# A change to a kernel

A Trainium2 kernel in Tile. Each change is traced through the code before it is run; then its result is given, and at the end why.

## The reference

~~~python
import numpy as np
import jax
import jax.numpy as jnp
def _softmax(x, axis=-1):
    return jax.nn.softmax(x, axis=axis)
def _gelu(x):
    return jax.nn.gelu(x, approximate=True)
def _silu(x):
    return jax.nn.silu(x)
def _sigmoid(x):
    return jax.nn.sigmoid(x)
def _layernorm(x, axis=-1, eps=1e-05):
    m = jnp.mean(x, axis=axis, keepdims=True)
    v = jnp.var(x, axis=axis, keepdims=True)
    return (x - m) / jnp.sqrt(v + eps)
def _scatter_add(tgt, idx, src, axis=0):
    return tgt.at[idx].add(src)
def _segment_sum(src, seg, n):
    return jax.ops.segment_sum(src, seg, n)
kernel_name = 'mk_cond_resid_d1_seqx_r2_c37050'
def setup_inputs(seed: int=0):
    np.random.seed(seed)
    _w = jnp.asarray
    def _rec_inputs():
        import jax
        import jax.numpy as jnp
        _rk = jax.random.key(seed)
        x = 7.22e-05 + 1 * jax.random.normal(jax.random.fold_in(_rk, 1), (8, 512, 1024), jnp.float32)
        _lenS = 512 - jax.random.randint(jax.random.fold_in(_rk, 7), (8,), 0, max(1, 512 // 4) + 1, jnp.int32)
        _lenS2 = 512 - jax.random.randint(jax.random.fold_in(_rk, 8), (8,), 0, max(1, 512 // 4) + 1, jnp.int32)
        cond_2048 = jax.random.bernoulli(jax.random.fold_in(_rk, 11), 0.5063, (8, 1024)).astype(jnp.float32)
        return (x, cond_2048)
    x, cond_2048 = _rec_inputs()
    def _L0_cond_setup():
        import jax, jax.numpy as jnp
        import numpy as np
        NH = 8
        NEG = -1e+30
        key = jax.random.key(seed)
        k1, k2, k3, k4 = jax.random.split(key, 4)
        B, D, T = (4, 512, 1024)
        x = jax.random.normal(k1, (B, D, T), dtype=jnp.float32)
        mask = jax.random.randint(k2, (B, T), 0, 2).astype(jnp.float32)
        lim = float(np.sqrt(6.0 / (D + D)))
        Wq = jax.random.uniform(k3, (D, D), dtype=jnp.float32, minval=-lim, maxval=lim)
        Wo = jax.random.uniform(k4, (D, D), dtype=jnp.float32, minval=-lim, maxval=lim)
        return {'x': x, 'mask': mask, 'Wq': Wq, 'Wo': Wo}
    _L0_cond_all = _L0_cond_setup()
    _L0_cond_in = {k: v for k, v in _L0_cond_all.items() if k in ('Wq', 'Wo')}
    del _L0_cond_all
    return {'x': x, 'cond_2048': cond_2048, 'L0_cond_Wq': _L0_cond_in['Wq'], 'L0_cond_Wo': _L0_cond_in['Wo']}
def reference(x, cond_2048, L0_cond_Wq, L0_cond_Wo):
    import jax
    import jax.numpy as jnp
    def _L0_cond_ref(x, mask, Wq, Wo):
        import jax, jax.numpy as jnp
        import numpy as np
        NH = 8
        NEG = -1e+30
        B, D, T = x.shape
        dk = D // NH
        scale = 1.0 / jnp.sqrt(jnp.asarray(dk, x.dtype))
        xt = jnp.transpose(x, (0, 2, 1))
        q = xt @ Wq.T
        qh = q.reshape(B, T, NH, dk).transpose(0, 2, 1, 3)
        scores = scale * jnp.einsum('bhqd,bhkd->bhqk', qh, qh)
        cmask = mask[:, None, None, :]
        rmask = mask[:, None, :, None]
        logits = (scores * cmask + (1.0 - cmask) * NEG) * rmask
        attn = jax.nn.softmax(logits, axis=-1)
        ctx = jnp.einsum('bhqk,bhkd->bhqd', attn, qh)
        ctx = ctx.transpose(0, 2, 1, 3).reshape(B, T, D)
        out = ctx @ Wo.T
        return jnp.transpose(out, (0, 2, 1))
    x = x + _L0_cond_ref(x, cond_2048, L0_cond_Wq, L0_cond_Wo)
    return x
_drawn_inputs = setup_inputs
def setup_inputs(seed=0):
    import zlib
    import numpy as np
    out = dict(_drawn_inputs(seed))
    spreads = {}
    factors = {}
    for name, (base, spread) in spreads.items():
        noise = np.random.default_rng([zlib.crc32(name.encode()), seed]).standard_normal(out[name].shape)
        drawn = base * np.exp(spread * noise) if base else spread * noise
        out[name] = jnp.asarray(drawn.astype(out[name].dtype))
    for name, factor in factors.items():
        out[name] = (out[name] * factor).astype(out[name].dtype)
    return out
~~~

## The kernel

This version passes the check below. Parts that the changes do not touch are left out, as marked.

~~~python
import math
from collections import defaultdict, deque
from contextlib import ExitStack
import concourse.bass as bass
import concourse.tile as tile
from concourse import mybir
from concourse.masks import make_identity
from concourse._compat import with_exitstack
F32 = mybir.dt.float32
I32 = mybir.dt.int32
AF = mybir.ActivationFunctionType
ALU = mybir.AluOpType
AX = mybir.AxisListType
PSUM = bass.MemoryType.PSUM
DRAM = bass.MemoryType.DRAM
NH = 8
NEG = -1e30
BIG = 3.0e38
Q = 32
SHORT = 544
LONG = 576
TINY = 1e-26
@with_exitstack
def attention_of_all_tokens(ctx, tc, x, mask, out, ident, wqT, woT):
    nc = tc.nc
    B, D, T = x.shape
    P = 128
    DK = D // NH
    SCALE = 1.0 / math.sqrt(DK)
    ND = D // P
    NT = T // P
    NB = 512
    NN = T // NB
    G = NB // P
    A = P // Q
    sb = ctx.enter_context(tc.tile_pool(name="gsb", bufs=2))
    ps = ctx.enter_context(tc.tile_pool(name="gps", bufs=2, space=PSUM))
    dr = ctx.enter_context(tc.tile_pool(name="gdr", bufs=2, space=DRAM))
    def bank(name):
        return ps.tile([P, NB], F32, tag="t", name=name, bufs=4)
    xs, cqs, ncs, npens = {}, {}, {}, {}
    def load_batch(b):
        xs[b] = []
        for c in range(ND):
            xt = sb.tile([P, T], F32, tag="x", name=f"x_{b}_{c}", bufs=ND)
            nc.sync.dma_start(xt, x[b, c * P : (c + 1) * P, :])
            xs[b].append(xt)
    def load_mask(b):
        cq = sb.tile([P, NT], F32, tag="cq", name=f"cq_{b}")
        with nc.allow_non_contiguous_dma(reason="a column of the mask"):
            nc.sync.dma_start(cq, mask[b].rearrange("(t p) -> p t", p=P))
        n = sb.tile([P, NB], F32, tag="nc", name=f"nc_{b}")
# ... lines 53 to 58 left out
        npen = sb.tile([P, T], F32, tag="npen", name=f"npen_{b}")
# ... lines 60 to 63 left out
    def prep_tasks(b, pr):
        nm = f"{b}_{pr}"
        qT = sb.tile([P, T], F32, tag="qT", name=f"qT_{nm}", bufs=1)
        def project(n):
# ... lines 68 to 80 left out
            for h in range(2):
                rows = slice(h * DK, (h + 1) * DK)
                q2 = sb.tile([P, T], F32, tag="q2", name=f"q2_{nm}_{h}", bufs=3)
# ... lines 84 to 86 left out
                k2 = sb.tile([P, NB], F32, tag="k2", name=f"k2_{nm}_{h}", bufs=3)
                nc.gpsimd.tensor_tensor(k2, q2[:, 0:NB], ncs[b], ALU.mult)
                q2s[b, pr, h], k2s[b, pr, h] = q2, k2
        def values():
            v = sb.tile([P, T], F32, tag="v", name=f"v_{nm}", bufs=1)
            nc.vector.transpose(
                v.rearrange("p (j b) -> p b j", j=Q), qT.rearrange("p (b j) -> p b j", j=Q)
            )
            vds[b, pr] = dr.tile([P, T], F32, tag="vd", name=f"vd_{nm}", bufs=3)
            nc.sync.dma_start(vds[b, pr], v)
        return [lambda n=n: project(n) for n in range(NN)] + [values]
    vds = {}
    def spread(b, pr, h):
        if (b, pr) not in vds:
            return
        v4 = sb.tile([P, DK, T // Q], F32, tag="v4", name=f"v4_{b}_{pr}_{h}", bufs=2)
        for a in range(A):
            nc.sync.dma_start(
                v4[a * Q : (a + 1) * Q, :, :].rearrange("i (d j) b -> i d (j b)", d=2),
                vds[b, pr][h * DK : (h + 1) * DK, :].rearrange("(d i) n -> i d n", i=Q),
            )
        v4s[b, pr, h] = v4
    es, rs, sums, ris, tes, rbs, cTs, avs = {}, {}, {}, {}, {}, {}, {}, {}
    def scores(u):
# ... lines 111 to 113 left out
        s = ps.tile([P, T], F32, tag="s", name=f"s_{nm}")
# ... lines 115 to 123 left out
        if c == 0:
            sums[b, pr, h] = sb.tile([P, NT], F32, tag="sum", name=f"sum_{nm}")
            rs[b, pr, h] = sb.tile([P, T // Q, NT, Q], F32, tag="r", name=f"r_{nm}")
        e = sb.tile([P, T], F32, tag="e", name=f"e_{nm}", bufs=3)
        least = sb.tile([P, 1], F32, tag="least", name=f"least_{nm}", bufs=4)
# ... lines 129 to 135 left out
    def turn(u):
        b, pr, h, c = u
        nc.vector.transpose(
            rs[b, pr, h][:, :, c, :], es.pop(u).rearrange("p (b j) -> p b j", j=Q)
        )
    def invert(head):
        ris[head] = sb.tile([P, NT], F32, tag="ri", name="ri_%d_%d_%d" % head)
        nc.vector.reciprocal(ris[head], sums.pop(head))
    def shares(head):
# ... lines 145 to 149 left out
        rt = sb.tile([NT, P], F32, tag="rt", name=f"rt_{nm}")
        nc.scalar.copy(rt, pt[:NT, :P])
        row = dr.tile([NT, P], F32, tag="row", name=f"row_{nm}")
        nc.sync.dma_start(row, rt)
        if h == 0:
            rbs[b, pr] = sb.tile([P, T], F32, tag="rb", name=f"rb_{nm}", bufs=1)
# ... lines 156 to 159 left out
    def attend(head, part):
# ... lines 161 to 180 left out
        if h == 0:
            tes[b, pr] = [
                sb.tile([P, NT, A, Q], F32, tag=f"te{m}", name=f"te{m}_{nm}", bufs=1)
                for m in range(2)
            ]
            cTs[b, pr] = [
                sb.tile([P, NB], F32, tag="cT", name=f"cT_{nm}_{n}", bufs=10) for n in range(NN)
# ... lines 188 to 205 left out
        if h == 1 and pr == ND - 1:
            outs.extend(lambda ec=ec, n=n: output(b, ec, n) for n in range(NN) for ec in range(ND))
    def output(b, ec, n):
        nm = f"{b}_{ec}_{n}"
        cols = slice(n * NB, (n + 1) * NB)
        xr = sb.tile([P, NB], F32, tag="xr", name=f"xr_{nm}")
# ... lines 212 to 221 left out
        o = sb.tile([P, NB], F32, tag="o", name=f"o_{nm}")
# ... lines 223 to 228 left out
    with tc.manual_schedule():
# ... lines 230 to 236 left out
        for i in range(len(heads) + 1):
            head = heads[i] if i < len(heads) else None
            before = heads[i - 1] if i else None
            if head:
                b, pr, h = head
                if h == 0:
                    nxt = order.index((b, pr)) + 1
                    if nxt < len(order):
                        preps.extend(prep_tasks(*order[nxt]))
                elif pr == ND - 2 and b + 1 < B:
                    load_batch(b + 1)
# ... lines 248 to 270 left out
def attention_of_kept_tokens(ctx, tc, x, mask, wq, wo, out, ident, wqT, woT, verdict, flag):
    nc = tc.nc
    B, D, T = x.shape
    P = 128
    DK = D // NH
    SCALE = 1.0 / math.sqrt(DK)
    ND = D // P
    NT = T // P
    NB = 512
    NN = T // NB
    G = NB // P
    A = P // Q
    NQ = 4
    NC = -(-LONG // P)
    LAST = NC - 1
    LP = LAST * P
    W = NC * P
    assert LP < SHORT < LONG == LP + DK and DK == P // 2
    NK = KH = END = 0
    sizes, places = [], []
    heads = [slice(h * DK, (h + 1) * DK) for h in range(2)]
    def fit_to(n):
        nonlocal NK, KH, END
        NK, KH, END = n, n // 2, n - LP
        assert DK % END == 0
        sizes[:] = [P] * LAST + [END]
        places[:] = [slice(END + c * P, END + (c + 1) * P) for c in range(LAST)] + [slice(0, END)]
    sb = ctx.enter_context(tc.tile_pool(name="fsb", bufs=2))
    ps = ctx.enter_context(tc.tile_pool(name="fps", bufs=2, space=PSUM))
    dr = ctx.enter_context(tc.tile_pool(name="fdr", bufs=2, space=DRAM))
    keep = ctx.enter_context(tc.tile_pool(name="keep", bufs=1))
    quadrant = keep.tile([P, A], F32, name="quadrant")
    within = keep.tile([P, Q], F32, name="within")
    key = keep.tile([P, NC], F32, name="key")
    kept = keep.tile([P, B], F32, name="kept")
    origin = keep.tile([P, B, NT], I32, name="origin")
    placed = keep.tile([P, B, NT], F32, name="placed")
    block_origin = keep.tile([P, B, NT], I32, name="block_origin")
    pads = keep.tile([P, B, NC], F32, name="pads")
    pens = keep.tile([P, B, NC], F32, name="pens")
    blanks = keep.tile([P, B, NC], F32, name="blanks")
    low = keep.tile([P, 2, LAST], F32, name="low")
    lowest = keep.tile([P, DK], F32, name="lowest")
    sums = [keep.tile([P, 2, NC], F32, name=f"sums_{i}") for i in range(2)]
    ris = [keep.tile([P, Q], F32, name=f"ris_{i}") for i in range(2)]
    homes = [keep.tile([B * NT, P], F32, name=f"home_{i}") for i in range(2)]
    seen = {}
    ranks = dr.tile([B * NT, P], F32, name="ranks", bufs=1)
    rows_of_x = [dr.tile([T + 1, D], F32, name=f"xd_{b}", bufs=1) for b in range(B)]
    def bank(name, tag="t"):
        return ps.tile([P, NB], F32, tag=tag, name=name, bufs=2)
# ... lines 322 to 324 left out
    def load_again(b, r):
        if r == 0:
            xs[b] = []
        xs[b].append(sb.tile([P, ND, NB], F32, tag="x", name=f"xe_{b}_{r}", bufs=NN))
        nc.sync.dma_start(
            xs[b][r], x[b, :, r * NB : (r + 1) * NB].rearrange("(d p) t -> p d t", d=ND)
        )
    def load_piece(b, r, queue=None):
        features = x[b].rearrange("(a d f) t -> d a f t", a=A, d=ND)
        if r == 0:
            xs[b] = []
        xs[b].append(sb.tile([P, ND, NB], F32, tag="x", name=f"x_{b}_{r}", bufs=NN))
        for d in range(ND):
            (queue or nc.sync).dma_start(
                xs[b][r][:, d, :], features[d][..., r * NB : (r + 1) * NB]
            )
    def turn_first(i):
        r, at = divmod(i * P, NB)
        pt = bank(f"xt_0_{i}", ("t", "av")[i % 2])
        for d in range(ND):
            nc.tensor.transpose(pt[:, d * P : (d + 1) * P], xs[0][r][:, d, at : at + P], ident)
        tag = "oc" if i < NC else "xin"
        xt = sb.tile([P, D], F32, tag=tag, name=f"xt_0_{i}", bufs=NC)
        nc.scalar.copy(
            xt.rearrange("p (a d f) -> p a d f", a=A, d=ND),
            pt.rearrange("p (d a f) -> p a d f", d=ND, a=A),
        )
        nc.gpsimd.dma_start(rows_of_x[0][i * P : (i + 1) * P, :], xt)
    def mean_first():
        xbars[0] = keep.tile([P, ND, NN], F32, name="xbar_0")
        for r in range(NN):
            nc.vector.tensor_reduce(xbars[0][:, :, r], xs[0][r], axis=AX.X, op=ALU.add)
    def turn(b, i):
        n = T // NQ
        r, at = divmod(i * n, NB)
        xt = sb.tile([P, n // Q, P], F32, tag="xt", name=f"xt_{b}_{i}", bufs=2)
# ... lines 361 to 364 left out
        def store():
            for a in range(A):
                to = rows_of_x[b][i * n : (i + 1) * n, a * P : (a + 1) * P]
                nc.sync.dma_start(
                    to.rearrange("(k t) c -> t k c", t=Q), xt[a * Q : (a + 1) * Q, :, :]
                )
        stores[1].append(store)
    def end_rows(b):
        nc.gpsimd.dma_start(rows_of_x[b][T : T + 1, :], seen["zero"])
    def add_features(b, i):
        r, d = divmod(i, ND)
        if i == 0:
            xbars[b] = sb.tile([P, ND, NN], F32, tag="xbar", name=f"xbar_{b}")
        junk = sb.tile([P, NB], F32, tag="junka", name=f"junka_{b}_{i}", bufs=1)
        nc.scalar.activation(junk, xs[b][r][:, d, :], AF.Copy, accum_out=xbars[b][:, d, r : r + 1])
    def mean_of(b):
        total = sb.tile([P, ND], F32, tag="total", name=f"total_{b}")
        nc.vector.tensor_tensor(total, xbars[b][:, :, 0], xbars[b][:, :, 1], ALU.add)
        xmeans[b] = sb.tile([P, ND, A], F32, tag="mean", name=f"mean_{b}")
        nc.vector.tensor_tensor(
            xmeans[b],
            total.unsqueeze(2).to_broadcast([P, ND, A]),
            quadrant.unsqueeze(1).to_broadcast([P, ND, A]),
            ALU.mult,
        )
    def place_ranks(b):
        rank = sb.tile([P, T], F32, tag="rank", name=f"rank_{b}", bufs=1)
        found = sb.tile([P, NC], F32, tag="found", name=f"found_{b}")
        if b:
            source = sb.tile([P, NC], I32, tag="source", name=f"source_{b}")
        else:
            source = keep.tile([P, NC], I32, name="source_0")
        searches[b] = rank, found, source
    def load_ranks(b, queue=None):
        place_ranks(b)
        (queue or nc.sync).dma_start(
            searches[b][0],
            ranks[b * NT : (b + 1) * NT, :].rearrange("c p -> (c p)").partition_broadcast(P),
        )
    def search(b, i):
        rank, found, source = searches[b]
        junk = sb.tile([P, T], F32, tag="junk", name=f"junk_{b}_{i}", bufs=1)
        col = slice(i, i + 1)
        n = T - i * P
        nc.vector.tensor_scalar(
            junk[:, :n], rank[:, i * P :], key[:, col], 0.0, ALU.is_le, ALU.add, accum_out=found[:, col]
        )
        nc.vector.tensor_scalar(source[:, col], found[:, col], float(i * P), None, ALU.add)
    def gather(b, i):
        n = sizes[i]
        if i == 0:
            xins[b] = []
        xin = sb.tile([P, D], F32, tag="xin", name=f"xin_{b}_{i}", bufs=NC)
        nc.gpsimd.indirect_dma_start(
            out=xin[:n, :],
            out_offset=None,
            in_=rows_of_x[b],
            in_offset=bass.IndirectOffsetOnAxis(ap=searches[b][2][:n, i : i + 1], axis=0),
        )
        xins[b].append(xin)
    def collect(b, i, tag="t", copy=None):
        n = sizes[i]
        xin = xins[b][i]
        pt = bank(f"xc_{b}_{i}", tag)
        for d in range(ND):
            nc.tensor.transpose(
                pt[:, d * n : (d + 1) * n], xin[:n, d * P : (d + 1) * P], ident[:n, :n]
            )
        (copy or nc.vector.tensor_copy)(
            xcs[b][:, :, i * P : i * P + n],
            pt[:, : ND * n].rearrange("p (d n) -> p d n", d=ND),
        )
    def put_mean(b):
        xcs[b] = sb.tile([P, ND, NK + 1], F32, tag="xc", name=f"xc_{b}", bufs=2)
        pm = bank(f"mean_{b}")
        for d in range(ND):
            nc.tensor.matmul(
                pm[d * Q : (d + 1) * Q, :A], within, xmeans[b][:, d, :], start=True, stop=True
            )
        nc.vector.tensor_scalar(xcs[b][:, :, NK], pm[:, :A], 1.0 / T, None, ALU.mult)
    qTs, qms, vs, tops, biases, shares = {}, {}, {}, {}, {}, {}
    def project(pair, hf):
        b, pr = pair
        nm = f"{b}_{pr}"
        if hf == 0:
            qTs[pair] = sb.tile([P, W], F32, tag="qT", name=f"qT_{nm}", bufs=2)
# ... lines 451 to 462 left out
        if hf == 1:
# ... lines 464 to 467 left out
            qms[pair] = sb.tile([P, 1], F32, tag="qm", name=f"qm_{nm}", bufs=4)
            nc.vector.tensor_copy(qms[pair], pq[:, KH : KH + 1])
    def turn_values(pair, last):
        nm = "%d_%d" % pair
        qT = qTs[pair]
        if not last:
            vs[pair] = sb.tile([P, NC, P], F32, tag="v", name=f"v_{nm}", bufs=2)
# ... lines 475 to 485 left out
    def square(pair):
        sq = sb.tile([P, NC, P], F32, tag="sq", name="sq_%d_%d" % pair, bufs=1)
        nc.scalar.activation(sq, vs[pair], AF.Square)
        return sq
    def top_of(pair, sq):
        nm = "%d_%d" % pair
        lengths = sb.tile([P, 2 * NC], F32, tag="len", name=f"len_{nm}")
        nc.vector.tensor_reduce(
            lengths,
            sq.rearrange("p c (h d) -> p (c h) d", h=2),
            axis=AX.X,
            op=ALU.add,
        )
        tops[pair] = sb.tile([P, 1], F32, tag="top", name=f"top_{nm}")
        nc.vector.tensor_reduce(tops[pair], lengths, axis=AX.X, op=ALU.max)
    def bias_of(pair):
        b, pr = pair
        nm = f"{b}_{pr}"
        pt = bank(f"top_{nm}")
        nc.tensor.transpose(pt[:, :P], tops.pop(pair).to_broadcast([P, P]), ident)
        m = sb.tile([P, 1], F32, tag="m", name=f"m_{nm}")
        note(nc.vector.tensor_reduce(m, pt[:, :P], axis=AX.X, op=ALU.max))
        nc.vector.tensor_scalar(m, m, -SCALE, None, ALU.mult)
        biases[pair] = sb.tile([P, NC], F32, tag="bias", name=f"bias_{nm}")
        nc.vector.tensor_scalar(biases[pair], pens[:, b, :], m, None, ALU.add)
    def blank_share(pair):
        b, pr = pair
        nm = f"{b}_{pr}"
        share = sb.tile([P, NC], F32, tag="share", name=f"share_{nm}")
        nc.scalar.activation(share, biases[pair], AF.Exp)
        nc.vector.tensor_tensor(share, share, blanks[:, b, :], ALU.mult)
        nc.vector.tensor_tensor(share, pads[:, b, :], share, ALU.subtract)
        shares[pair] = share
# ... lines 519 to 521 left out
    def note(read):
        reader[0] = reader[0] or read.ins.name
    def scores(pair, c):
        qT, nm = qTs[pair], "%d_%d_%d" % (*pair, c)
        acc = sums[pair[1] % 2]
        if c < LAST:
            e = sb.tile([P, 2, 2, KH], F32, tag="e", name=f"e_{nm}", bufs=4)
            s = [ps.tile([P, 2, NB], F32, tag="s", name=f"s_{nm}_{h}") for h in range(2)]
# ... lines 530 to 542 left out
        else:
            e = sb.tile([P, 2, KH], F32, tag="el", name=f"el_{nm}")
            s = ps.tile([P, 2, NB], F32, tag="s", name=f"s_{nm}")
# ... lines 546 to 566 left out
    def weigh(pair, c, cross):
# ... lines 568 to 572 left out
        for r in range(2):
            rows = slice(r * DK, (r + 1) * DK)
            hf = r ^ cross
            for h in range(2):
# ... lines 577 to 583 left out
                if reader[1]:
                    tc.add_manual_dep(mm.ins, reader[1], behind, reason="other row tiles' banks")
                    reader[1] = None
    def weigh_behind(pair, before, c):
        cross = c in (2, 4)
        reader[1], reader[0] = reader[0], None
        if c == 0:
            if before:
                weigh(before, LAST - 1, cross)
                weigh(before, LAST, cross)
            return
        if c > 1:
            weigh(pair, c - 2, cross)
        weigh(pair, c - 1, cross)
    def place_contexts(pair):
        cTs[pair] = sb.tile([P, NK], F32, tag="cT", name="cT_%d_%d" % pair, bufs=2 * ND)
        return cTs[pair]
    def end_values(pair):
        cT = place_contexts(pair)
        for hf, av in enumerate(avs.pop(pair)):
            nc.scalar.copy(cT[:, hf * KH : (hf + 1) * KH], av[:, :KH])
    def end_values_last(pair):
        cT = place_contexts(pair)
        for hf, av in enumerate(avs.pop(pair)):
            cols = slice(hf * KH, (hf + 1) * KH)
            nc.vector.tensor_tensor(cT[:, cols], av[:, :KH], rbs[pair][:, cols], ALU.mult)
        nc.vector.tensor_copy(cT[:, NK - 1 : NK], qms.pop(pair))
    def spread(pair, inv):
        rb = rbs[pair] = sb.tile([P, W], F32, tag="rb", name="rb_%d_%d" % pair)
# ... lines 613 to 624 left out
    def inverses(pair):
        b, pr = pair
        acc, ri = sums[pr % 2], ris[pr % 2]
        nc.vector.tensor_tensor(
            acc, acc, shares.pop(pair).unsqueeze(1).to_broadcast([P, 2, NC]), ALU.add
        )
        nc.vector.tensor_tensor(low, low, acc[:, :, :LAST], ALU.min)
        nc.vector.tensor_scalar(acc[:, :, :LAST], acc[:, :, :LAST], TINY, None, ALU.max)
        inv = ri[:, : 2 * NC].rearrange("p (h c) -> p h c", h=2)
        nc.vector.reciprocal(inv[:, :, :LAST], acc[:, :, :LAST])
        nc.vector.tensor_copy(inv[:, :, LAST], acc[:, :, LAST])
        return inv
    def invert(pair):
# ... lines 638 to 640 left out
        rt = sb.tile([P, Q], F32, tag="rt", name=f"rt_{b}_{pr}")
        nc.vector.transpose(rt, ri)
        row = dr.tile([2, NC, A, Q], F32, tag="row", name=f"row_{b}_{pr}")
# ... lines 644 to 647 left out
        rb = sb.tile([P, W], F32, tag="rb", name=f"rb_{b}_{pr}")
# ... lines 649 to 654 left out
    def sum_last(pair):
        rb = rbs[pair]
        end = rb[:, LP : LP + DK]
        nc.vector.tensor_tensor(end, end, rb[:, LP + DK : W], ALU.add)
        nc.vector.tensor_tensor(lowest, lowest, end, ALU.min)
        nc.vector.tensor_scalar(end, end, TINY, None, ALU.max)
        nc.vector.reciprocal(end, end)
    def contexts(pair):
        sum_last(pair)
        cT, rb = cTs[pair], rbs.pop(pair)
        nc.vector.tensor_tensor(cT, cT, rb[:, :NK], ALU.mult)
        nc.vector.tensor_copy(cT[:, NK - 1 : NK], qms.pop(pair))
    ods, gs, wholes, pos = {}, {}, {}, {}
    def place_outputs(b):
        if b not in ods:
            ods[b] = dr.tile([NK, D], F32, tag="od", name=f"od_{b}")
        return ods[b]
    def output(b, i, k, of=2):
# ... lines 673 to 690 left out
        oc = sb.tile([P, D], F32, tag="oc", name=f"oc_{b}_{i}", bufs=NC)
# ... lines 692 to 695 left out
    def begin_output(b, i):
# ... lines 697 to 706 left out
        pa = sb.tile([P, D], F32, tag="xin", name=f"pa_{b}_{i}", bufs=NC)
        note(nc.scalar.copy(pa[:n, :], po[:n, :]))
        partials[i] = pa
    def end_output(b, i, tag):
        n = sizes[i]
        od = place_outputs(b)
        po = bank(f"po_{b}_{i}", tag)
        nc.tensor.matmul(
            po[:n, :],
            cTs[b, ND - 1][:, i * P : i * P + n],
            woT[:, ND - 1, :],
            start=True,
            stop=True,
        )
        oc = sb.tile([P, D], F32, tag="oc", name=f"oc_{b}_{i}", bufs=NC)
        nc.vector.tensor_tensor(oc[:n, :], po[:n, :], partials[i][:n, :], ALU.add)
        nc.sync.dma_start(od[places[i], :], oc[:n, :])
    def place_blocks():
        for a in range(A):
            for j in range(A):
                nc.vector.tensor_copy(
                    block_origin[a * Q : (a + 1) * Q, :, j::A],
                    placed[j * Q : (j + 1) * Q, :, a * (NT // A) : (a + 1) * (NT // A)],
                )
    def in_blocks(t):
        return t.rearrange("(k f) (a n) -> a f k n", f=Q, a=A)
    def load_rows(b, i):
        g = sb.tile([P, D], F32, tag="g", name=f"g_{b}_{i}", bufs=NT)
        rows = rows_of_x[b][:T, :].rearrange("(a n) c -> a n c", a=A)
        nc.sync.dma_start(g, rows[:, i * Q : (i + 1) * Q, :])
        gs[b, i] = g
    def finish_blocks(b, i):
        if i == 0:
            wholes[b] = sb.tile([P, D // Q, T // A], F32, tag="whole", name=f"whole_{b}", bufs=1)
        whole = wholes[b]
        nc.vector.transpose(
            whole[:, :, i * Q : (i + 1) * Q], gs.pop((b, i)).rearrange("p (k f) -> p k f", f=Q)
        )
        n = NT if b + 3 < B else G
        if (i + 1) % n == 0:
            cols = slice((i + 1 - n) * Q, (i + 1) * Q)
            def store():
                for a in range(A):
                    nc.sync.dma_start(
                        in_blocks(out[b])[a][:, :, cols], whole[a * Q : (a + 1) * Q, :, cols]
                    )
            stores[0].append(store)
    def fetch_last(b):
        for i in range(NT):
            tag, bufs = ("xin", NC) if i < NC else ("g", NT)
            g = sb.tile([P, D], F32, tag=tag, name=f"g_{b}_{i}", bufs=bufs)
            rows = min(NK, END + (i + 1) * P)
            nc.gpsimd.indirect_dma_start(
                out=g,
                out_offset=None,
                in_=ods[b][0:rows, :],
                in_offset=bass.IndirectOffsetOnAxis(ap=origin[:, b, i : i + 1], axis=0),
            )
            gs[b, i] = g
    def fetch(b, i):
        nc.gpsimd.indirect_dma_start(
            out=gs[b, i],
            out_offset=None,
            in_=ods[b],
            in_offset=bass.IndirectOffsetOnAxis(ap=block_origin[:, b, i : i + 1], axis=0),
            compute_op=ALU.add,
        )
    def finish_tokens(b, i):
        r, at = divmod(i * P, NB)
        xr = xs[b][r][:, :, at : at + P]
        pt = bank(f"o_{b}_{i}", ("t", "av")[i % 2])
        for d in range(ND):
            cols = slice(d * P, (d + 1) * P)
            nc.tensor.transpose(pt[:, cols], gs[b, i][:, cols], ident)
        nc.vector.tensor_tensor(xr, pt.rearrange("p (d t) -> p d t", d=ND), xr, ALU.add)
        nc.scalar.dma_start(
            out[b, :, i * P : (i + 1) * P].rearrange("(d p) t -> p d t", d=ND), xr
        )
    def issue_stores():
        for store in stores[1]:
            store()
        stores[1] = stores[0]
        stores[0] = []
    pairs = [(b, pr) for b in range(B) for pr in range(ND)]
    def load_weights(w, nm, queue=None):
        ws = []
        for e in range(ND):
            t = sb.tile([P, D], F32, tag="g", name=f"{nm}_{e}", bufs=NT)
            (queue or nc.sync).dma_start(t, w[e * P : (e + 1) * P, :])
            ws.append(t)
        return ws
    def turn_weights(wT, nm, d, tag="t"):
        pt = bank(f"{nm}_t{d}", tag)
        for e in range(ND):
            nc.tensor.transpose(
                pt[:, e * P : (e + 1) * P], weights[nm][e][:, d * P : (d + 1) * P], ident
            )
        nc.scalar.copy(wT[:, d, :], pt)
    def early():
        BC = B * NT
        mrow = keep.tile([BC, P], F32, name="mrow")
        nc.sync.dma_start(mrow, mask.rearrange("b (c p) -> (b c) p", p=P))
        for r in range(NN):
            load_piece(0, r)
        make_identity(nc, ident)
        ones = keep.tile([P, P], F32, name="ones")
        nc.gpsimd.memset(ones, 1.0)
        upto = keep.tile([P, P], F32, name="upto")
        before = keep.tile([BC, B, NT], F32, name="before")
        same = keep.tile([BC, B], F32, name="same")
        def where(t, src, pattern, op, base, mult):
            nc.gpsimd.affine_select(
                t, src, pattern=pattern, compare_op=op, fill=0.0, base=base, channel_multiplier=mult
            )
        where(upto, ones, [[1, P]], ALU.is_ge, 0, -1)
        where(same, ones[:BC, :B], [[-NT, B]], ALU.is_ge, 0, 1)
        where(same, same, [[NT, B]], ALU.is_ge, NT - 1, -1)
        nc.gpsimd.tensor_copy(before, same.unsqueeze(2).to_broadcast([BC, B, NT]))
        where(before, before, [[NT, B], [1, NT]], ALU.is_gt, 0, -1)
        nc.gpsimd.iota(
            key, pattern=[[P, NC]], base=0, channel_multiplier=1, allow_small_or_imprecise_dtypes=True
        )
        for ri in ris:
            nc.gpsimd.memset(ri, 1.0)
        nc.vector.tensor_reduce(
            quadrant, ident.rearrange("p (a f) -> p a f", a=A), axis=AX.X, op=ALU.add
        )
        nc.vector.tensor_reduce(
            within, ident.rearrange("p (a f) -> p f a", a=A), axis=AX.X, op=ALU.add
        )
        totals = keep.tile([BC, 2], F32, name="totals")
        spread = keep.tile([BC, 2, P], F32, name="spread")
        odd = keep.tile([BC, P], F32, name="odd")
        nc.vector.tensor_reduce(totals[:, 0:1], mrow, axis=AX.X, op=ALU.add)
        nc.vector.tensor_tensor(odd, mrow, mrow, ALU.mult)
        nc.vector.tensor_tensor(odd, odd, mrow, ALU.not_equal)
        nc.vector.tensor_reduce(totals[:, 1:2], odd, axis=AX.X, op=ALU.add)
        nc.vector.tensor_copy(spread, totals.unsqueeze(2).to_broadcast([BC, 2, P]))
        pt = bank("mcol_t")
        nc.tensor.transpose(pt[:, :BC], mrow, ident[:BC, :BC])
        mcol = keep.tile([P, BC], F32, name="mcol")
        nc.scalar.copy(mcol, pt[:, :BC])
        pr = bank("rank_t")
        nc.tensor.matmul(pr[:BC, :P], mcol, upto, start=True, stop=False)
        nc.tensor.matmul(
            pr[:BC, :P], before.rearrange("p b c -> p (b c)"), spread[:, 0, :], start=False, stop=True
        )
        pk = bank("kept_t", "av")
        nc.tensor.matmul(pk[:, 0:B], spread[:, 0, :], same, start=True, stop=True)
        nc.tensor.matmul(pk[:, B : B + 1], spread[:, 1, :], ones[:BC, 0:1], start=True, stop=True)
        rank = keep.tile([BC, P], F32, name="rank_row")
        nc.scalar.copy(rank, pr[:BC, :P])
        nc.gpsimd.dma_start(ranks, rank)
        seen["mrow"], seen["rank"] = mrow, rank
        nc.vector.tensor_copy(kept, pk[:, 0:B])
        most = keep.tile([P, 2], F32, name="most")
        nc.vector.tensor_scalar(most[:, 1:2], pk[:, B : B + 1], float(T), None, ALU.mult)
        place_ranks(0)
        for r in range(NN):
            pt = bank(f"rank_{r}")
            for i in range(G):
                chunk = r * G + i
                nc.tensor.matmul(
                    pt[:, i * P : (i + 1) * P],
                    ident[:BC, chunk : chunk + 1].to_broadcast([BC, P]),
                    rank,
                    start=True,
                    stop=True,
                )
            nc.scalar.copy(searches[0][0][:, r * NB : (r + 1) * NB], pt)
        for i in range(NT):
            turn_first(i)
        nc.vector.tensor_scalar(key[DK:P, LAST:NC], key[DK:P, LAST:NC], float(-DK), None, ALU.add)
        nc.vector.tensor_reduce(most[:, 0:1], kept, axis=AX.X, op=ALU.max)
        nc.vector.tensor_tensor(most[:, 0:1], most[:, 0:1], most[:, 1:2], ALU.add)
        nc.vector.tensor_scalar(verdict, most[:, 0:1], float(2 * T), None, ALU.min)
        nc.vector.memset(low, 1.0)
        nc.vector.memset(lowest, 1.0)
        nc.vector.memset(flag, 1)
        seen["zero"] = keep.tile([1, D], F32, name="zero")
        nc.vector.memset(seen["zero"], 0.0)
        for b in range(2):
            end_rows(b)
        for b in range(B):
            nc.vector.tensor_scalar(pads[:, b, :], key, kept[:, b : b + 1], None, ALU.is_ge)
        nc.vector.tensor_scalar(pens, pads, NEG, None, ALU.mult)
        for i in range(NC):
            search(0, i)
        mean_first()
    def count_blanks():
        for c in range(LAST):
            nc.vector.tensor_scalar(blanks[:, :, c], kept, -1.0, float(NK), ALU.mult, ALU.add)
        nc.vector.tensor_scalar(
            blanks[:DK, :, LAST], kept[:DK, :], -1.0, float(KH), ALU.mult, ALU.add
        )
        nc.vector.tensor_scalar(blanks[:DK, :, LAST], blanks[:DK, :, LAST], 0.0, None, ALU.max)
        nc.vector.tensor_scalar(
            blanks[DK:P, :, LAST], kept[DK:P, :], -1.0, float(NK), ALU.mult, ALU.add
        )
        nc.vector.tensor_scalar(
            blanks[DK:P, :, LAST], blanks[DK:P, :, LAST], float(KH), None, ALU.min
        )
    def place_all():
        BC = B * NT
        mrow, rank = seen["mrow"], seen["rank"]
        home, wrap = homes
        nc.vector.tensor_scalar(home, rank, float(-NK), None, ALU.add)
        nc.vector.tensor_tensor(home, home, mrow, ALU.mult)
        nc.vector.tensor_scalar(home, home, float(NK - 1 + END), None, ALU.add)
        nc.vector.tensor_scalar(wrap, home, float(NK), float(-NK), ALU.is_ge, ALU.mult)
        nc.vector.tensor_tensor(home, home, wrap, ALU.add)
    def turn_places():
        BC = B * NT
        pt = bank("home_t")
        nc.tensor.transpose(pt[:, :BC], homes[0], ident[:BC, :BC])
        nc.vector.tensor_copy(placed, pt[:, :BC].rearrange("p (b c) -> p b c", c=NT))
        nc.vector.tensor_copy(origin, placed)
    def plan():
        todo = defaultdict(list)
        held = {}
        def put(b, pr, c, task, *args, rank=0):
            todo[b, pr, c].append((rank, task, args))
        def squares(pair):
            turn_values(pair, True)
            held[pair] = square(pair)
        def bias_and_share(pair):
            bias_of(pair)
            blank_share(pair)
        for p, (b, pr) in enumerate(pairs[:-1]):
            ahead = pairs[p + 1]
            put(b, pr, 0, project, ahead, 0, rank=5)
            put(b, pr, 1, project, ahead, 1, rank=5)
            put(b, pr, 2, turn_values, ahead, False, rank=5)
            put(b, pr, 3, squares, ahead, rank=5)
            put(b, pr, 4, lambda pair: top_of(pair, held.pop(pair)), ahead, rank=0)
            put(b, pr, 4, bias_and_share, ahead, rank=4)
        for n in range(1, B):
            if n == 1:
                turns = [(0, 0, 2), (0, 0, 4), (0, 1, 0), (0, 1, 1)]
                finds = [(0, 1, 2), (0, 1, 3), (0, 1, 4), (0, 2, 0), (0, 2, 1)]
                feats = [(0, 0, 2)] * 2 + [(0, 0, 3)] * 2 + [(0, 0, 4)] * 2 + [(0, 1, 0), (0, 1, 1)]
                takes = finds
                means, mean = (0, 1, 3), (0, 2, 2)
                turned = [(0, 2, 2), (0, 2, 3), (0, 2, 3), (0, 2, 4), (0, 2, 4)]
            else:
                b = n - 2
                if n == 2:
                    loads = [(0, 1, 3), (0, 1, 4)]
                    turns = [(0, 2, 2), (0, 2, 4), (0, 3, 1), (0, 3, 2)]
                    feats = [(0, 2, 3)] * 2 + [(0, 2, 4)] * 2
                    feats += [(0, 3, 0), (0, 3, 1), (0, 3, 2), (0, 3, 4)]
                else:
                    loads = [(b, 0, 1), (b, 0, 2)]
                    turns = [(b, 1, 1), (b, 2, 1), (b, 3, 1), (b, 3, 2)]
                    feats = [(b, 1, 1), (b, 1, 2), (b, 1, 4), (b, 2, 1), (b, 2, 2), (b, 2, 4)]
                    feats += [(b, 3, 2), (b, 3, 4)]
                for r in range(NN):
                    put(*loads[r], load_piece, n, r)
                put(b, 2, 0, load_ranks, n)
                finds = takes = [(b + 1, 0, i) for i in range(NC)]
                means, mean = (b + 1, 0, 1), (b + 1, 0, 2)
                turned = [(b + 1, 1, 2), (b + 1, 1, 2), (b + 1, 2, 2), (b + 1, 2, 2), (b + 1, 2, 0)]
            for i in range(NQ):
                put(*turns[i], turn, n, i, rank=1)
            for i in range(NN * ND):
                put(*feats[i], add_features, n, i, rank=1)
            for i in range(NC):
                put(*finds[i], search, n, i)
                put(*takes[i], gather, n, i, rank=2)
                put(*turned[i], collect, n, i, rank=6)
            put(*means, mean_of, n)
            put(*mean, put_mean, n, rank=5.5)
        for b in range(B - 1):
            nxt = b + 1
            if b < B - 3:
                for i in range(LAST - 1):
                    put(nxt, i + 1, 3, output, b, i, 0, rank=6)
                    put(nxt, i + 1, 4, output, b, i, 1, rank=6)
                put(nxt, 3, 2, output, b, LAST, 0, 1, rank=6)
                put(nxt + 1, 0, 3, output, b, LAST - 1, 0, rank=6)
                put(nxt + 1, 0, 4, output, b, LAST - 1, 1, rank=6)
                after = [(nxt + 1, i // NC, i % NC) for i in range(4 * NC)]
                firsts, slots = after[3:], after[6:]
                ends = [(1, 4), (2, 0), (2, 1), (2, 4), (3, 0), (3, 0), (3, 1), (3, 4)]
                ends = [(nxt + 1, *at) for at in ends]
            elif b == B - 3:
                for i in range(LAST - 1):
                    put(nxt, i + 1, 3, output, b, i, 0, rank=6)
                    put(nxt, i + 1, 4, output, b, i, 1, rank=6)
                put(nxt, 3, 2, output, b, LAST - 1, 0, 1, rank=6)
                put(nxt, 3, 2, output, b, LAST, 0, 1, rank=6)
                firsts = [(nxt, 3, i) for i in range(NC)] + [(nxt + 1, 0, i) for i in range(NT - NC)]
                slots = [(nxt + 1, 0, (i + 1) // 2) for i in range(NT)]
                ends = [(0, 3), (0, 4), (1, 0), (1, 1), (1, 1), (1, 2), (1, 4), (2, 0)]
                ends = [(nxt + 1, *at) for at in ends]
            else:
                put(nxt, 0, 4, output, b, 0, 0, 1, rank=6)
                put(nxt, 1, 2, output, b, LAST, 0, 1, rank=6)
                put(nxt, 1, 3, output, b, 1, 0, 1, rank=6)
                put(nxt, 1, 4, output, b, 2, 0, 1, rank=6)
                put(nxt, 2, 3, output, b, 3, 0, 1, rank=6)
                slots = [(nxt, 2, 4)] + [(nxt, 3, (i + 1) // 2) for i in range(NT - 1)]
                ends = [(nxt, 3, c) for c in (1, 2, 3, 4, 4)]
                firsts = [(nxt, 1, 2), (nxt, 1, 3), (nxt, 1, 4), (nxt, 2, 0)]
                firsts += [(nxt, 2, i) for i in range(4)]
            for i in range(NT):
                put(*firsts[i], load_rows, b, i, rank=1)
                put(*slots[i], fetch, b, i, rank=3)
            for i, at in enumerate(ends):
                put(*at, finish_blocks, b, i, rank=2)
        last = B - 1
        for r in range(NN):
            put(last, 0, 1 + r, load_again, last, r)
        for i in range(LAST):
            put(last, 3, 1 + i, begin_output, last, i, rank=7)
        for d in range(ND):
            put(0, 3, 3 + d // 2, turn_weights, woT, "wo", d, rank=7)
        put(0, 1, 1, place_all, rank=1)
        put(0, 1, 2, turn_places, rank=7)
        for b in range(2, B):
            put(0, 2, b % NC, end_rows, b, rank=2)
        put(0, 2, 2, place_blocks, rank=0)
        return todo
    def late(n):
        fit_to(n)
        ods.clear()
        begun.clear()
        reader[:] = None, None
        weights["wq"] = load_weights(wq, "wq")
        mean_of(0)
        for i in range(NC):
            gather(0, i)
        count_blanks()
        for r in range(NN):
            load_piece(1, r, nc.gpsimd)
        load_ranks(1, nc.gpsimd)
        put_mean(0)
        for i in range(NC):
            collect(0, i, ("t", "av")[i % 2], nc.scalar.copy)
            if i < ND:
                turn_weights(wqT, "wq", i, ("av", "t")[i % 2])
        weights["wo"] = load_weights(wo, "wo", nc.gpsimd)
        for hf in range(2):
            project(pairs[0], hf)
        turn_values(pairs[0], False)
        turn_values(pairs[0], True)
        top_of(pairs[0], square(pairs[0]))
        bias_of(pairs[0])
        blank_share(pairs[0])
        todo = plan()
        inv = None
        for p, pair in enumerate(pairs):
            b, pr = pair
            before = pairs[p - 1] if p else None
            final = p + 1 == len(pairs)
            for c in range(NC):
                scores(pair, c)
                weigh_behind(pair, before, c)
                if c == 0 and before:
                    end_values(before)
                    if final:
                        inv = inverses(before)
                    else:
                        invert(before)
                tasks = sorted(todo[b, pr, c], key=lambda t: t[0])
                for rank, task, args in tasks:
                    if rank < 5:
                        task(*args)
                if final and c == 1:
                    spread(before, inv)
                    contexts(before)
                elif before and not final and c == 3:
                    contexts(before)
                for rank, task, args in tasks:
                    if rank >= 5:
                        task(*args)
                issue_stores()
        last = pairs[-1]
        weigh_behind(None, last, 0)
        spread(last, inverses(last))
        begin_output(B - 1, LAST)
        sum_last(last)
        end_values_last(last)
        for j, i in enumerate((0, LAST, *range(1, LAST))):
            end_output(B - 1, i, ("t", "av")[j % 2])
        for i in range(5, NT):
            finish_blocks(B - 2, i)
        issue_stores()
        worst = sb.tile([P, 2], F32, tag="worst", name="worst")
        nc.vector.tensor_reduce(
            worst[:, 0:1], low.rearrange("p h c -> p (h c)"), axis=AX.X, op=ALU.min
        )
        nc.vector.tensor_reduce(worst[:, 1:2], lowest, axis=AX.X, op=ALU.min)
        nc.vector.tensor_tensor(worst[:, 0:1], worst[:, 0:1], worst[:, 1:2], ALU.min)
        pt = bank("worst_t")
        nc.tensor.transpose(pt[:1, :P], worst[:, 0:1], ident)
        one = sb.tile([1, 1], F32, tag="one", name="one")
        nc.vector.tensor_reduce(one, pt[:1, :P], axis=AX.X, op=ALU.min)
        nc.vector.tensor_scalar(one, one, TINY, None, ALU.is_lt)
        nc.vector.tensor_copy(flag, one)
        issue_stores()
        fetch_last(B - 1)
        for i in range(NT):
            finish_tokens(B - 1, i)
    return early, late
@with_exitstack
def turn_all_weights(ctx, tc, weights, ident):
    nc = tc.nc
    P, ND, D = weights[0][1].shape
    sb = ctx.enter_context(tc.tile_pool(name="wsb", bufs=2 * ND))
    ps = ctx.enter_context(tc.tile_pool(name="wps", bufs=2, space=PSUM))
    for k, (w, wT) in enumerate(weights):
        rows = []
        for e in range(ND):
            t = sb.tile([P, D], F32, tag="w", name=f"w_{k}_{e}")
            nc.sync.dma_start(t, w[e * P : (e + 1) * P, :])
            rows.append(t)
        for d in range(ND):
            pt = ps.tile([P, D], F32, tag="wt", name=f"wt_{k}_{d}")
            for e in range(ND):
                nc.tensor.transpose(
                    pt[:, e * P : (e + 1) * P], rows[e][:, d * P : (d + 1) * P], ident
                )
            nc.scalar.copy(wT[:, d, :], pt)
@with_exitstack
def kernel_body(
    ctx: ExitStack,
    tc: tile.TileContext,
    x: bass.AP,
    mask: bass.AP,
    wq: bass.AP,
    wo: bass.AP,
    out: bass.AP,
):
    nc = tc.nc
    B, D, T = x.shape
    P = 128
    ND = D // P
    const = ctx.enter_context(tc.tile_pool(name="const", bufs=1))
    ident = const.tile([P, P], F32, name="ident")
    wqT = const.tile([P, ND, D], F32, name="wqT")
    woT = const.tile([P, ND, D], F32, name="woT")
    verdict = const.tile([P, 1], I32, name="verdict")
    flag = const.tile([1, 1], I32, name="flag")
    with ExitStack() as pools:
        early, late = attention_of_kept_tokens(
            pools, tc, x, mask, wq, wo, out, ident, wqT, woT, verdict, flag
        )
        with tc.manual_schedule():
            early()
        fit = nc.values_load(verdict[0:1, 0:1], min_val=0, max_val=2 * T)
        with tc.If(fit < SHORT) as short:
            with tc.manual_schedule():
                late(SHORT)
        with short.Else():
            with tc.If(fit < LONG):
                with tc.manual_schedule():
                    late(LONG)
    again = nc.values_load(flag[0:1, 0:1], min_val=0, max_val=1)
    with tc.If(again > 0):
        turn_all_weights(tc, [(wq, wqT), (wo, woT)], ident)
        attention_of_all_tokens(tc, x, mask, out, ident, wqT, woT)
_INS = ['x', 'cond_2048', 'L0_cond_Wq', 'L0_cond_Wo']
_OUTS = [((8, 512, 1024), 'float32')]
def kernel(**inputs):
    import numpy as _np
    import concourse.bacc as _bacc
    import concourse.tile as _tile
    from concourse import mybir as _mybir
    from concourse.bass_utils import run_bass_kernel_spmd as _run
    nc = _bacc.Bacc("TRN2", target_bir_lowering=False, num_devices=1)
    arrays, args = {}, []
    for name in _INS:
        a = _np.ascontiguousarray(inputs[name])
        arrays[f"in_{name}_dram"] = a
        args.append(nc.dram_tensor(f"in_{name}_dram", a.shape, _mybir.dt.from_np(a.dtype), kind="ExternalInput").ap())
    for i, (shape, dtype) in enumerate(_OUTS):
        dt = _mybir.dt.from_np(_np.dtype(dtype))
        args.append(nc.dram_tensor(f"out_{i}_dram", shape, dt, kind="ExternalOutput").ap())
    with _tile.TileContext(nc) as tc:
        kernel_body(tc, *args)
    r = _run(nc, [arrays], core_ids=[0])
    got = tuple(r.results[0][f"out_{i}_dram"] for i in range(len(_OUTS)))
    return got[0]
~~~

## The check

Each version is built for the chip and then run in the instruction-level simulator with its race detector on. The run must end, and the outputs must be finite and agree with the reference within bounds. A version can fail by a data race, a semaphore race, a deadlock, NaN or inf, wrong values, a read of memory that it has not written, or a refusal by the build. The simulator fills memory that was never written with NaN and refuses most reads of bytes that still belong to an earlier tile. Tile gives a tile its slot at its first write; tiles of one tag take their slots in the order in which the code first writes them, while other ready work may be reordered; a deadlock over slots is found when the kernel is built. The race detector takes semaphore waits and drains, with what follows from them, as order. Queue order serves between TensorE's matmuls and transposes, except in the row-tile case below; on another engine it does not order a compute instruction's write after an earlier compute instruction's read, whatever the distance. It also counts as data races, when nothing orders them, two engines on one PSUM bank and 32-partition quadrant, reads included; two matmuls from different row tiles of one tiling mode into one bank and quadrant; and two Pool instructions in which different Q7 cores both read or both write the same 16 partitions, the cores being counted from each operand's start partition. A wait on an engine's compute instruction covers its earlier compute instructions. Most reads of SBUF or PSUM bytes last written under another tensor's name are refused, padding included.

## Change 1, to the kernel above

~~~diff
--- before.py
+++ after.py
@@ -987,7 +987,7 @@
                 put(nxt + 1, 0, 4, output, b, LAST - 1, 1, rank=6)
                 after = [(nxt + 1, i // NC, i % NC) for i in range(4 * NC)]
                 firsts, slots = after[3:], after[6:]
-                ends = [(1, 4), (2, 0), (2, 1), (2, 4), (3, 0), (3, 0), (3, 1), (3, 4)]
+                ends = [(1, 4), (2, 0), (2, 1), (2, 4), (3, 0), (3, 0), (3, 1), (3, 1)]
                 ends = [(nxt + 1, *at) for at in ends]
             elif b == B - 3:
                 for i in range(LAST - 1):
@@ -995,20 +995,19 @@
                     put(nxt, i + 1, 4, output, b, i, 1, rank=6)
                 put(nxt, 3, 2, output, b, LAST - 1, 0, 1, rank=6)
                 put(nxt, 3, 2, output, b, LAST, 0, 1, rank=6)
-                firsts = [(nxt, 3, i) for i in range(NC)] + [(nxt + 1, 0, i) for i in range(NT - NC)]
-                slots = [(nxt + 1, 0, (i + 1) // 2) for i in range(NT)]
-                ends = [(0, 3), (0, 4), (1, 0), (1, 1), (1, 1), (1, 2), (1, 4), (2, 0)]
+                firsts = [(nxt, 2 + i // NC, i % NC) for i in range(2, 2 + NT)]
+                slots = [(nxt, 3, 4)] + [(nxt + 1, 0, i // 2) for i in range(NT - 1)]
+                ends = [(0, 2), (0, 2), (0, 4), (1, 0), (1, 1), (1, 1), (1, 2), (1, 4)]
                 ends = [(nxt + 1, *at) for at in ends]
             else:
                 put(nxt, 0, 4, output, b, 0, 0, 1, rank=6)
-                put(nxt, 1, 2, output, b, LAST, 0, 1, rank=6)
-                put(nxt, 1, 3, output, b, 1, 0, 1, rank=6)
+                put(nxt, 1, 2, output, b, 1, 0, 1, rank=6)
+                put(nxt, 1, 3, output, b, LAST, 0, 1, rank=6)
                 put(nxt, 1, 4, output, b, 2, 0, 1, rank=6)
-                put(nxt, 2, 3, output, b, 3, 0, 1, rank=6)
-                slots = [(nxt, 2, 4)] + [(nxt, 3, (i + 1) // 2) for i in range(NT - 1)]
-                ends = [(nxt, 3, c) for c in (1, 2, 3, 4, 4)]
-                firsts = [(nxt, 1, 2), (nxt, 1, 3), (nxt, 1, 4), (nxt, 2, 0)]
-                firsts += [(nxt, 2, i) for i in range(4)]
+                put(nxt, 2, 2, output, b, 3, 0, 1, rank=6)
+                firsts = [(nxt, 1 + i // NC, i % NC) for i in range(NT)]
+                slots = [(nxt, 2, 3), (nxt, 2, 4)] + [(nxt, 3, i // 2) for i in range(NT - 2)]
+                ends = [(nxt, 3, c) for c in (0, 1, 1, 2, 2, 4)]
             for i in range(NT):
                 put(*firsts[i], load_rows, b, i, rank=1)
                 put(*slots[i], fetch, b, i, rank=3)
@@ -1089,7 +1088,7 @@
         end_values_last(last)
         for j, i in enumerate((0, LAST, *range(1, LAST))):
             end_output(B - 1, i, ("t", "av")[j % 2])
-        for i in range(5, NT):
+        for i in range(NT - 2, NT):
             finish_blocks(B - 2, i)
         issue_stores()
         worst = sb.tile([P, 2], F32, tag="worst", name="worst")
~~~

### Trace

1. The hunks in order. B=8, ND=4, NC=5, NT=8, LAST=4, G=4.
 - Branch b < B-3: the last `finish_blocks` moves from (nxt+1,3,4) to (nxt+1,3,1). It touches tags g and whole, and the output store.
 - Branch b == B-3 (b=5): new `firsts`, `slots` and `ends`. They touch g, DRAM od_5, rows_of_x[5] and whole_5.
 - Last branch (b=6): `output` of chunks LAST, 1 and 3 moves, with new `firsts`, `slots` and six `ends`. They touch oc, bank "t", od_6, g and whole_6.
 - Tail: the loop runs over 6 and 7 instead of 5 to 7.

2. Order inside a step. `tasks = sorted(todo[b, pr, c], key=lambda t: t[0])` runs ranks below 5 first, then the rest, and `issue_stores()` closes the step. `load_rows` has rank 1, `finish_blocks` 2, `fetch` 3 and `output` 6. So a finish must sit in a later step than its fetch, and a fetch must sit in a later step than the last output it needs.

3. Hunk 1, b=4. `slots = after[6:]` gives fetches at (6,1,1), (1,2), (1,3), (1,4), (2,0), (2,1), (2,2), (2,3). Ends are (1,4), (2,0), (2,1), (2,4), (3,0), (3,0), (3,1), (3,1). Each is later than its fetch, and finish 6 stays ahead of finish 7 because the sort is stable. The single store (b+3 < 8, so n=8) is appended at (6,3,1) and issued at the end of (6,3,2). This closes.

4. Do the g slots free in time for b=5? `firsts = [(nxt, 2 + i // NC, i % NC) for i in range(2, 2 + NT)]` with nxt=6 gives (6,2,2), (2,3), (2,4), (3,0), (3,1), (3,2), (3,3), (3,4). With bufs=8, g_5_i takes g_4_i's slot.
 - i=0: finish at (6,1,4), load at (6,2,2).
 - i=3: finish at (2,4), load at (3,0).
 - i=4: finish at (3,0), load at (3,1).
 - i=7: finish at (3,1), load at (3,4). The old end (3,4) would have had rank 2 behind the rank 1 load; hunk 1 puts it ahead.
 There is no slot cycle here.

5. b=5 fetches: `slots = [(nxt, 3, 4)] + [(nxt + 1, 0, i // 2) ...]` gives (6,3,4), (7,0,0), (0,0), (0,1), (0,1), (0,2), (0,2), (0,3). Load 0 at (6,2,2) precedes fetch 0. Ends are (7,0,2), (0,2), (0,4), (1,0), (1,1), (1,1), (1,2), (1,4), and each is in a later step than its fetch. For i=1 that is (0,0) before (0,2); for i=7, (0,3) before (1,4). `gs` always has its key.

6. Is od_5 complete when fetch 0 reads it? The unchanged context puts `output, b, i, 0` at (nxt, i+1, 3) and `output, b, i, 1` at (nxt, i+1, 4) for i in range(LAST-1), that is i=0,1,2. These land at (6,1,3)/(6,1,4), (6,2,3)/(6,2,4) and (6,3,3)/(6,3,4). Chunks 3 and 4 come at (6,3,2) with of=1. The second half of chunk 2 is therefore at (6,3,4) with rank 6, while `fetch(5,0)` is at (6,3,4) with rank 3. The fetch is written first. The old first slot was (7,0,0), one step after the last output.

7. Could `output(5,2,0)` alone already have filled the rows? Most of the body of `output` is left out. What prints is `k, of=2` and one oc tile [P, D] per chunk. Chunks with `0, 1` finish in a single call, so a call with k=0 of 2 does half of the work and the call with k=1 completes it. Whether the halves divide the contraction or the columns, part of od_5[places[2], :] is still unwritten when fetch 0 is issued. The exact write is unseen, but a redundant second call is not a plausible reading.

8. What does fetch 0 read? `in_=ods[b]` names all NK rows, indexed by `block_origin[:, b, 0]`. Its tokens follow `load_rows` with i=0: 0–31, 256–287, 512–543 and 768–799. At a keep rate of about one half, kept tokens in 512–543 have ranks near 259 to 275. Chunk 2 covers ranks of about 256 to 383 (`places[2]` starts at END+256). So some indexed rows very probably fall in chunk 2, and the declared source covers it regardless.

9. What do those bytes hold? `od` lives in the DRAM pool dr with bufs=2. The fetches of od_3 ended at (5,2,3). The write from `output(5,2,1)` comes later in program order and becomes a write after read, so Tile orders it behind the gather rather than before it. The order is fixed and wrong. This is a read of another tile's bytes, not a race. The 128-token gather goes out from the Pool queue with no wait for a write that does not yet exist.

10. Branch b=6. Outputs at (7,0,4), (1,2), (1,3), (1,4), (2,2); contexts of pair (6,3) come at (7,0,3), before all of them. Fetches at (2,3), (2,4), (3,0), (3,0), (3,1), (3,1), (3,2), (3,2) all follow (2,2), so od_6 is complete. Loads at (1,0) to (2,2) follow the b=5 finishes: load 3 at (1,3) after (1,0), load 7 at (2,2) after (1,4). Finishes 0 to 5 at (3,0), (3,1), (3,1), (3,2), (3,2), (3,4) each follow their fetch. Finishes 6 and 7 are the tail's `range(NT - 2, NT)`, so all eight are covered.

11. Tag whole, bufs=1. whole_4 is stored at the end of (6,3,2), and whole_5 is first written at (7,0,2). whole_5's second half is finished at (1,4) and issued at the end of (2,0), while whole_6 starts at (3,0). This closes.

12. Weighing. Slots, stores and keys all line up. The one fault is the b=5 first fetch at (6,3,4), ranked ahead of the last `output` of chunk 2 in the same step. It holds on every schedule because program order itself is wrong. The forecast is a refused read of od_5 rows still holding od_3's bytes; stale finite values would be the fallback if that read went unchecked.

Verdict before the run: it reads memory that it has not written, or goes out of bounds (chance of passing: 4 in 100).

### Result

The version produced NaN or inf.

~~~text
NonfiniteError: od_5_6182 has 9216 nan elements, 14.0625% of the runs that the gather moves
~~~

## Trying a fix

Step 6 finds it: `od_5_6182` is `ods[5]`, and `fetch` at (6,3,4) with rank 3 precedes the rank 6 `output` of chunk 2. The 9216 NaN elements equal 18 × 512 of 128 × 512, likely 18 indexed rows. The first slot must follow that output.

~~~diff
--- before.py
+++ after.py
@@ -997,5 +997,5 @@
                 put(nxt, 3, 2, output, b, LAST, 0, 1, rank=6)
                 firsts = [(nxt, 2 + i // NC, i % NC) for i in range(2, 2 + NT)]
-                slots = [(nxt, 3, 4)] + [(nxt + 1, 0, i // 2) for i in range(NT - 1)]
+                slots = [(nxt + 1, 0, 0)] + [(nxt + 1, 0, i // 2) for i in range(NT - 1)]
                 ends = [(0, 2), (0, 2), (0, 4), (1, 0), (1, 1), (1, 1), (1, 2), (1, 4)]
                 ends = [(nxt + 1, *at) for at in ends]
~~~

The first gather moves to (7,0,0), after the last `output` of batch 5 at (6,3,4), so Tile orders it behind the write of chunk 2. Its finish stays at (7,0,2), two steps later. Three gathers now share (7,0,0), but all loads precede them and no slot changes hands earlier. The slots for batches 0 to 4 and 6 already follow their outputs. The remaining risk is a fault in the moved outputs or a left-out line that the NaN hid. Chance of passing: 90 in 100.

The patched version passed the check.

The run confirms that moving the first gather of b=5 to (7,0,0) removes the NaN; the patched version was not run on a chip. It cures the fault. Given up is only the one-step-earlier start of that gather; the other moved slots, loads and finishes stay. The run does not test the hunks alone, nor confirm that 18 whole rows were missing, which rests on the left-out body of `output`.

## Why change 1 failed

Tile's dependencies follow program order, and the sort by rank in `late` sets that order inside a step, so a gather placed ahead of the write it needs gets no wait for it. The kernel before the change kept the first fetch of b=5 at (7,0,0), one step after the last `output`. A chip would be harmed (not run): by the code, the gather would add whatever those DRAM rows held before chunk 2's result arrived.

The trace in hindsight. The cause was found, but its form was forecast wrongly: the run met NaN, not a refused read. Steps 6 to 8 decided it, by setting `fetch(5,0)` at rank 3 against `output(5,2,1)` at rank 6 in (6,3,4). The patched version passed with only the first fetch slot moved, which bears this out.

Step 9 is false in "This is a read of another tile's bytes": the message reports NaN elements under the name od_5, so its unwritten rows read as NaN. Step 12 repeats this with "a refused read of od_5 rows still holding od_3's bytes", and its fallback, "stale finite values", is false too.

Steps 6 and 7 rested partly on the left-out body of `output`. The result narrows the doubt: 18 whole rows fit the 32 tokens 512–543, while a half-column gap would need 36 rows, more than those tokens give, so the k=0 call likely stores nothing of chunk 2.

To carry over. When a schedule table moves a gather to an earlier step, or a write of its source to a later one, compare the gather's step and its rank within that step with the last call that completes each chunk of its source, including calls the change leaves untouched.
